# Rescheduling of the input transposes, and of the last batch's output projection and its PSUM banks up to the start of the feed-forward part

A Trainium2 kernel in raw Bass, reviewed for correctness before it was run.

## The reference

~~~python
import numpy as np
import jax
import jax.numpy as jnp
def _softmax(x, axis=-1):
    return jax.nn.softmax(x, axis=axis)
def _gelu(x):
    return jax.nn.gelu(x, approximate=True)
def _silu(x):
    return jax.nn.silu(x)
def _sigmoid(x):
    return jax.nn.sigmoid(x)
def _layernorm(x, axis=-1, eps=1e-05):
    m = jnp.mean(x, axis=axis, keepdims=True)
    v = jnp.var(x, axis=axis, keepdims=True)
    return (x - m) / jnp.sqrt(v + eps)
def _scatter_add(tgt, idx, src, axis=0):
    return tgt.at[idx].add(src)
def _segment_sum(src, seg, n):
    return jax.ops.segment_sum(src, seg, n)
kernel_name = 'mk_seq_postln_d1_jaxref_r4_b56138'
def setup_inputs(seed: int=0):
    np.random.seed(seed)
    _w = jnp.asarray
    def _L0_attn_setup():
        import jax, jax.numpy as jnp
        import numpy as np
        import math
        D_MODEL = 512
        NUM_HEADS = 16
        HEAD_DIM = D_MODEL // NUM_HEADS
        key = jax.random.key(seed)
        k_x, k_wqkv, k_bqkv, k_wo, k_bo = jax.random.split(key, 5)
        B, S = (2, 512)
        scale = 1.0 / math.sqrt(D_MODEL)
        return {'x': jax.random.normal(k_x, (B, S, D_MODEL), dtype=jnp.float32), 'w_qkv': jax.random.normal(k_wqkv, (3 * D_MODEL, D_MODEL), dtype=jnp.float32) * scale, 'b_qkv': jax.random.normal(k_bqkv, (3 * D_MODEL,), dtype=jnp.float32) * 0.01, 'w_out': jax.random.normal(k_wo, (D_MODEL, D_MODEL), dtype=jnp.float32) * scale, 'b_out': jax.random.normal(k_bo, (D_MODEL,), dtype=jnp.float32) * 0.01}
    _L0_attn_in = _L0_attn_setup()
    def _L0_ffn_setup():
        import jax, jax.numpy as jnp
        import numpy as np
        ZERO_POINT = 128.0
        def _dequant(wq, scale):
            return (wq.astype(jnp.float32) - ZERO_POINT) * scale[:, None]
        key = jax.random.key(seed)
        ks = jax.random.split(key, 7)
        H, I = (512, 2048)
        B, S = (2, 512)
        hidden_state = jax.random.normal(ks[0], (B, S, H), dtype=jnp.float32)
        gate_w = jax.random.randint(ks[1], (I, H), 0, 64, dtype=jnp.int32)
        up_w = jax.random.randint(ks[2], (I, H), 0, 64, dtype=jnp.int32)
        down_w = jax.random.randint(ks[3], (H, I), 0, 64, dtype=jnp.int32)
        gate_scale = jax.random.uniform(ks[4], (I,), dtype=jnp.float32) * 0.02
        up_scale = jax.random.uniform(ks[5], (I,), dtype=jnp.float32) * 0.02
        down_scale = jax.random.uniform(ks[6], (H,), dtype=jnp.float32) * 0.02
        return {'hidden_state': hidden_state, 'gate_w': gate_w, 'gate_scale': gate_scale, 'up_w': up_w, 'up_scale': up_scale, 'down_w': down_w, 'down_scale': down_scale}
    _L0_ffn_in = _L0_ffn_setup()
    _d = {'L0_attn_x': _L0_attn_in['x'], 'L0_attn_w_qkv': _L0_attn_in['w_qkv'], 'L0_attn_b_qkv': _L0_attn_in['b_qkv'], 'L0_attn_w_out': _L0_attn_in['w_out'], 'L0_attn_b_out': _L0_attn_in['b_out'], 'L0_ffn_gate_w': _L0_ffn_in['gate_w'], 'L0_ffn_gate_scale': _L0_ffn_in['gate_scale'], 'L0_ffn_up_w': _L0_ffn_in['up_w'], 'L0_ffn_up_scale': _L0_ffn_in['up_scale'], 'L0_ffn_down_w': _L0_ffn_in['down_w'], 'L0_ffn_down_scale': _L0_ffn_in['down_scale']}
    _x0 = _d['L0_attn_x']
    _d['L0_attn_x'] = jax.random.normal(jax.random.fold_in(jax.random.key(seed), 1), (4, 512, 512), dtype=_x0.dtype)
    del _x0
    return _d
def reference(L0_attn_x, L0_attn_w_qkv, L0_attn_b_qkv, L0_attn_w_out, L0_attn_b_out, L0_ffn_gate_w, L0_ffn_gate_scale, L0_ffn_up_w, L0_ffn_up_scale, L0_ffn_down_w, L0_ffn_down_scale):
    def _L0_attn_ref(x, w_qkv, b_qkv, w_out, b_out):
        import jax, jax.numpy as jnp
        import numpy as np
        import math
        D_MODEL = 512
        NUM_HEADS = 16
        HEAD_DIM = D_MODEL // NUM_HEADS
        B, S, D = x.shape
        H, Hd = (NUM_HEADS, HEAD_DIM)
        qkv = jnp.einsum('bsd,ed->bse', x, w_qkv) + b_qkv
        qkv = qkv.reshape(B, S, 3, H, Hd)
        q = jnp.transpose(qkv[:, :, 0], (0, 2, 1, 3))
        k = jnp.transpose(qkv[:, :, 1], (0, 2, 1, 3))
        v = jnp.transpose(qkv[:, :, 2], (0, 2, 1, 3))
        scores = jnp.einsum('bhqd,bhkd->bhqk', q, k) / math.sqrt(Hd)
        causal = jnp.triu(jnp.full((S, S), -jnp.inf, dtype=scores.dtype), k=1)
        scores = scores + causal[None, None]
        attn = jax.nn.softmax(scores, axis=-1)
        out = jnp.einsum('bhqk,bhkd->bhqd', attn, v)
        out = jnp.transpose(out, (0, 2, 1, 3)).reshape(B, S, D)
        return jnp.einsum('bsd,ed->bse', out, w_out) + b_out
    def _L0_ffn_ref(hidden_state, gate_w, gate_scale, up_w, up_scale, down_w, down_scale):
        import jax, jax.numpy as jnp
        import numpy as np
        ZERO_POINT = 128.0
        def _dequant(wq, scale):
            return (wq.astype(jnp.float32) - ZERO_POINT) * scale[:, None]
        Wg = _dequant(gate_w, gate_scale)
        Wu = _dequant(up_w, up_scale)
        Wd = _dequant(down_w, down_scale)
        g = jnp.einsum('bsh,ih->bsi', hidden_state, Wg)
        u = jnp.einsum('bsh,ih->bsi', hidden_state, Wu)
        h = jax.nn.silu(g) * u
        return jnp.einsum('bsi,hi->bsh', h, Wd)
    x = L0_attn_x
    x = _layernorm(x + _L0_attn_ref(x, L0_attn_w_qkv, L0_attn_b_qkv, L0_attn_w_out, L0_attn_b_out), axis=-1)
    x = _layernorm(x + _L0_ffn_ref(x, L0_ffn_gate_w, L0_ffn_gate_scale, L0_ffn_up_w, L0_ffn_up_scale, L0_ffn_down_w, L0_ffn_down_scale), axis=-1)
    return x
_drawn_inputs = setup_inputs
def setup_inputs(seed=0):
    import zlib
    import numpy as np
    out = dict(_drawn_inputs(seed))
    spreads = {}
    factors = {}
    for name, (base, spread) in spreads.items():
        noise = np.random.default_rng([zlib.crc32(name.encode()), seed]).standard_normal(out[name].shape)
        drawn = base * np.exp(spread * noise) if base else spread * noise
        out[name] = jnp.asarray(drawn.astype(out[name].dtype))
    for name, factor in factors.items():
        out[name] = (out[name] * factor).astype(out[name].dtype)
    return out
~~~

## The kernel before

This version passed the check below.

Parts that the change does not touch are left out, as marked.

~~~python
import concourse.bass as bass
from concourse import mybir
from contextlib import ExitStack
from itertools import chain
def postln_block_kernel(nc: bass.Bass, x, w_qkv, b_qkv, w_out, b_out, gate_w, gate_scale, up_w, up_scale,
                        down_w, down_scale, out):
    F32, F32R, I32, U32 = mybir.dt.float32, mybir.dt.float32r, mybir.dt.int32, mybir.dt.uint32
    BF16 = mybir.dt.bfloat16
    ALU, ACT = mybir.AluOpType, mybir.ActivationFunctionType
    P = 128
    B, S, D = x.shape
    HD = 32
    H = D // HD
    I = gate_w.shape[0]
    ND = D // P
    NT = S // P
    NI = I // P
    HG = P // HD
    NG = H // HG
    NE = 3 * D
    QH = NT // 2
    GROUPS = B * NG
    SCALE = float(HD) ** -0.5
    EPS = 1e-5
    ZERO_POINT = 128.0
    EXACT = 257
    FLOOR = -3.0e38
    TPR = 4
    STEPS = 16
    SCORE_STEPS = {0: (0, (2,)), 3: (0, (3,)), 8: (1, (0, 1))}
    PER_GROUP = len(SCORE_STEPS)
    MAX_STEPS = {0: (0, 2, (0, 1, 2, 3)), 3: (0, 3, (0, 1)), 4: (0, 3, (2, 3)),
                 8: (1, 0, (0, 1, 2, 3)), 9: (1, 1, (0, 1)), 10: (1, 1, (2, 3))}
    EXP_STEPS = {1: (0, 2, (0, 1)), 2: (0, 2, (2, 3)), 4: (0, 3, (0, 1)), 5: (0, 3, (2, 3)),
                 9: (1, 0, (0, 1)), 10: (1, 0, (2, 3)), 11: (1, 1, (0, 1)), 13: (1, 1, (2, 3))}
    def tasks_of(hf):
        pairs = [(hf, kb, heads, (QH * hf, QH * hf + 1)) for kb in range(QH * hf + 1) for heads in ((0, 1), (2, 3))]
        return pairs + [(hf, QH * hf + 1, tuple(range(HG)), (QH * hf + 1,))]
    TASKS = tasks_of(0) + tasks_of(1)
    BLOCKS = len(TASKS)
    TASK_STEPS = [0, 0, 2, 8, 8, 10, 10, 12, 12, 15]
    PRODUCTS = [(0, 1), (2,), (3, 4), (5, 6), (7, 8), (9,)]
    PRODUCT_STEPS = [8, 8, 12, 12, STEPS, STEPS]
    INVERSE_STEP = 15
    SLOTS = 6
    X_STEPS = [4, 4, 6, 6]
    W_TILES = [(kind, n) for n in range(2) for kind in "qk"] + [("v", t) for t in range(NT)] + [
        (kind, n) for n in range(2, NG) for kind in "qk"] + [("o", n) for n in range(ND)]
    NW = len(W_TILES)
    W_STEPS = {(0, 4): 8, (0, 7): 9, (1, 2): 12, (1, 4): 10, (1, 7): 11, (1, 9): 13, (1, 13): 14, (2, 2): 15}
    W_ORDER = list(range(8)) + [W_STEPS[at] for at in sorted(W_STEPS)]
    def w_tile(kind, n):
        return W_TILES.index((kind, n))
    def w_row(i):
        kind, n = W_TILES[i]
        return "qkvo".index(kind) * D + n * P
    MM = 3 * ND
    LAST = B - 1
    EVEN = [8, 0, 0, 4, 0, 4, 8, 0, 6, 0, 6, 0, 6, 0, 0, 6]
    def filling(G):
        b, g = divmod(G, NG)
        ahead = [("q", G + 2), ("k", G + 2)] if G + 2 < GROUPS else []
        if G == 0:
            return [("v", 0, t) for t in range(NT)], EVEN
        if G == 1:
            return [("q", 2), ("k", 2), ("q", 3)], [8, 0, 0, 4, 0, 4, 8, 3, 0, 3, 2, 0, 0, 4, 0, 0]
        if G == 2:
            return [("k", 3)] + ahead, [8, 0, 0, 4, 0, 0, 0, 0, 6, 0, 6, 0, 6, 0, 0, 6]
        if g == 0:
            return [("v", b, QH), ("v", b, QH + 1)] + ahead, EVEN
        if g == 1:
            return [("o", b - 1, 0), ("o", b - 1, 1)] + ahead, EVEN
        if g == 3:
            return ([("v", b + 1, 0), ("v", b + 1, 1)] + ahead, EVEN) if b < LAST else ([], [0] * STEPS)
        before = [("o", b - 1, t) for t in range(QH, NT)] if b > 0 else []
        jobs = before + ahead
        counts, skip = list(EVEN), 2 * MM - len(before) * MM
        for s in range(STEPS):
            taken = min(skip, counts[s])
            counts[s], skip = counts[s] - taken, skip - taken
            counts[s] = max(0, min(counts[s], MM * len(jobs) - sum(counts[:s])))
        return jobs, counts
    def tasks_at(s):
        return [i for i in range(BLOCKS) if TASK_STEPS[i] == s]
    def products_at(s):
        return [m for m in range(len(PRODUCTS)) if PRODUCT_STEPS[m] == s]
    def x_at(G, s):
        return [t for t in range(NT) if X_STEPS[t] == s] if G % NG == 2 else []
    FILLING = [filling(G) for G in range(GROUPS)]
    ENDED = {}
    for G, (jobs, counts) in enumerate(FILLING):
        for n, job in enumerate(jobs):
            step = next(s for s in range(STEPS) if sum(counts[:s + 1]) >= MM * (n + 1))
            ENDED.setdefault(G * STEPS + step + 1, []).append(job)
    WORK = 3
    PLACE = {}
    OUT_STEP = 5
    class Banks:
        def __init__(self):
            self.uses, self.ended, self.busy, self.now = [0] * WORK, list(range(-WORK, 0)), {}, 0
        def start(self, job):
            free = [i for i in range(WORK) if i not in self.busy.values()]
            i = min(free, key=lambda n: self.ended[n])
            PLACE[job] = (i, self.uses[i])
            self.uses[i] += 1
            self.busy[job] = i
        def end(self, job):
            self.now += 1
            self.ended[self.busy.pop(job)] = self.now
        def whole(self, *jobs):
            for job in jobs:
                self.start(job)
                self.end(job)
        def part(self, jobs, done, count):
            for n in range(done, done + count):
                if n % MM == 0:
                    self.start(jobs[n // MM])
                if n % MM == MM - 1:
                    self.end(jobs[n // MM])
    banks = Banks()
    banks.whole(("x", 0, 0), ("w", 0), ("x", 0, 1), ("x", 0, 2), ("x", 0, 3), ("w", 1), ("q", 0), ("k", 0), ("w", 2),
                ("w", 3), ("q", 1), ("w", 4), ("w", 5), ("k", 1), ("w", 6), ("w", 7))
    for G, (jobs, counts) in enumerate(FILLING):
        for s in range(STEPS):
            for i in tasks_at(s):
                banks.whole(("t", G, i))
            for t in x_at(G, s):
                banks.whole(("x", G // NG + 1, t))
            if (G, s) in W_STEPS:
                banks.whole(("w", W_STEPS[G, s]))
            if s == INVERSE_STEP:
                banks.whole(("r", G))
            banks.part(jobs, sum(counts[:s]), counts[s])
    for t in range(QH):
        PLACE["o", B - 1, t] = (WORK + t, 0)
    for t in range(QH, NT):
        banks.start(("o", B - 1, t))
    for t in range(QH, NT):
        banks.end(("o", B - 1, t))
    y1_dram = nc.dram_tensor("y1_scratch", (B * S, D), F32, kind="Internal").ap()
    gate_short = nc.dram_tensor("gate_short", (I, D), BF16, kind="Internal").ap()
    up_short = nc.dram_tensor("up_short", (I, D), BF16, kind="Internal").ap()
    down_short = nc.dram_tensor("down_short", (D, I), BF16, kind="Internal").ap()
    x_v = x.rearrange("b (t p) d -> b p t d", p=P)
    y1_v = y1_dram.rearrange("(b t p) d -> b p t d", p=P, t=NT)
    out_v = out.rearrange("b (t p) d -> b p t d", p=P)
    assert NI // TPR == B
# ... lines 148 to 152 left out
    FIRST_PIECES = [("g", 0), ("u", 0), ("g", 1), ("u", 1), ("d", 0, 0), ("d", 0, 1)]
    def pieces_at(i, short=False):
        first = [("d", 0, 2), ("d", 0, 3)] if i == 0 else []
        ahead = [("g", i + 2), ("u", i + 2)] if i + 2 < NI else []
        r, t = i // TPR + 1, i % TPR
        if r == NI // TPR:
            return first + ahead + [("y", t)]
        if short:
            return first + ahead + ([("d", r, 2 * t - NT), ("d", r, 2 * t - NT + 1)] if t >= QH else [])
        return first + ahead + [("d", r, t)]
    PIECES = FIRST_PIECES + [p for i in range(NI) for p in pieces_at(i)]
    WEIGHTS = [p for p in PIECES if p[0] != "y"]
    SHORT_PIECES = FIRST_PIECES + [p for i in range(NI) for p in pieces_at(i, True)]
    SHORT_WEIGHTS = [p for p in SHORT_PIECES if p[0] != "y"]
    INTS = 2
    HIDS = NT
    HELD = [NI - 1, NI - 5, NI - 6, NI - 10]
    MORE_FIRST, KEPT_FIRST = HELD[-1], NI - HIDS
    LEVEL_FRONT, LEVEL_INVERSE, LEVEL_PROBS = 40, 16, 24
    SHIFTS = 2
    CHUNKS = NI // TPR
    TURNS = list(range(9)) + [("y", 0)] + list(range(9, 12)) + [("y", 2)] + list(range(12, NI))
    LOADS = len(scan_v) * B
    PER_SCAN = 2
    SCAN_FIRST = 2
    SCAN_AT = [(SCAN_FIRST, 10), (SCAN_FIRST, 14)] + [(SCAN_FIRST + n, s) for n in range(1, LOADS) for s in (6, 14)]
# ... lines 179 to 181 left out
    with ctx:
        def sb(name, shape, dt=F32, where=ctx):
            return where.enter_context(nc.sbuf_tensor(name, shape, dt))
        def sem(name):
            return ctx.enter_context(nc.semaphore(name))
# ... lines 187 to 230 left out
        P_WIDTH = [(qb + 1) * P for qb in range(NT)]
# ... lines 232 to 253 left out
        SPARE = D - 2 * NI
# ... lines 255 to 261 left out
        ffn.close()
        raw = ExitStack()
        sb("ahead_of_weights", [P, 2 * HIDS * S + ND * S + (NT + INTS + 1) * D + 3 * ND * TPR * P + 2 * NI + SPARE], F32, raw)
        gateT_wide = sb("gateT_wide", [P, ND, I], F32, raw)
        upT_wide = sb("upT_wide", [P, ND, I], F32, raw)
        downT_wide = sb("downT_wide", [P, NI, D], F32, raw)
        raw.close()
        exact_weights, wide_weights = (gateT, upT, downT), (gateT_wide, upT_wide, downT_wide)
        bank = [ctx.enter_context(nc.psum_tensor(f"bank{i}", [P, 512], F32)) for i in range(8)]
        score, work, pv_acc = bank[0:HG], bank[HG:HG + WORK] + bank[0:QH], bank[HG + WORK]
        gate_acc, up_acc, down_acc = bank[0:4:2], bank[1:4:2], bank[4:8]
        piece_bank = [gate_acc[1], up_acc[1]]
        consts_ready = sem("consts_ready")
        pool_step = sem("pool_step")
        act_warm = sem("act_warm")
        bias_qk_loaded = sem("bias_qk_loaded")
        bias_v_loaded = sem("bias_v_loaded")
        bias_o_loaded = sem("bias_o_loaded")
        x_first = [sem(f"x_first{t}") for t in range(NT)]
        w_loaded = [sem(f"w_loaded{i}") for i in range(NW)]
        w_hi_done = sem("w_hi_done")
        x_loaded = sem("x_loaded")
        z_loaded = sem("z_loaded")
        res_ready = sem("res_ready")
        work_full = [sem(f"work_full{i}") for i in range(WORK + QH)]
        work_drained = [sem(f"work_drained{i}") for i in range(WORK + QH)]
        x_hi_done = sem("x_hi_done")
        score_full = [sem(f"score_full{j}") for j in range(HG)]
        max_done = sem("max_done")
        exp_done = sem("exp_done")
        inv_done = sem("inv_done")
        inv_widened = sem("inv_widened")
        pv_full = sem("pv_full")
        normed = sem("normed")
        att_hi_done = sem("att_hi_done")
# ... lines 297 to 337 left out
        def wait_alone(eng, sem, value):
            value = eng.to_reg(value) if not isinstance(value, int) else value
            eng.wait_ge(consts_ready, 1)
            eng.wait_ge(sem, value)
        def turns_of(ahead):
            return TURNS if ahead else list(range(NI))
        def piece_place(piece, weights):
            gateT, upT, downT = weights
            kind, n = piece[:2]
            if kind == "g":
                return gateT[:, :, n * P:(n + 1) * P]
            if kind == "u":
                return upT[:, :, n * P:(n + 1) * P]
            if kind == "d":
                return downT[:, TPR * n:TPR * (n + 1), piece[2] * P:(piece[2] + 1) * P]
            return yT_next[:, n, :].rearrange("p (t q) -> p t q", t=NT)
        def first_bank(i):
            return 1 if i == 0 else 0
        def hid_place(b, i):
            if isinstance(b, int) and b == LAST and MORE_FIRST <= i < KEPT_FIRST:
                return hid_hi_more[:, i - MORE_FIRST, :], hid_lo_more[:, i - MORE_FIRST, :]
            return hid_hi[:, i % HIDS, :], hid_lo[:, i % HIDS, :]
        def full_by(n, weights):
            return n + 1 if weights is wide_weights else sum(piece[0] == "y" for piece in PIECES[:n + 1])
        def piece_evicted(piece, order=WEIGHTS):
            if piece[0] == "y":
                return yT_kept, piece[1] + 1
            return fw_placed, order.index(piece) + 1
        def wait_full(eng, *job):
            i, n = PLACE[job]
            eng.wait_ge(work_full[i], n + 1)
        def wait_drained(eng, *job):
            i, n = PLACE[job]
            eng.wait_ge(work_drained[i], n + 1)
        def bank_of(*job):
            return work[PLACE[job][0]]
        def drained_of(*job):
            return work_drained[PLACE[job][0]]
        def evict_task(eng, G, i, copy):
            wait_full(eng, "t", G, i)
            copy(probsT[:, (G * BLOCKS + i) % SLOTS, :], bank_of("t", G, i)[:, :]).then_inc(drained_of("t", G, i), 1)
        def residual(b):
            return scan_buf if b == LAST else z_tok
        block = ctx.enter_context(nc.Block())
        @block.sync
        def _(sp):
# ... lines 384 to 417 left out
            def load_scan(n):
# ... lines 419 to 422 left out
                sp.dma_start(scan_buf[:, :, :].bitcast(I32),
                             scan_v[n % len(scan_v)][n // len(scan_v)]).then_inc(scan_loaded, 16)
            def load_short(r):
                sp.wait_ge(short_ready[r], 48)
# ... lines 427 to 436 left out
            for G in range(GROUPS):
# ... lines 438 to 445 left out
                if g == 3 and b > 0:
                    if b == LAST:
                        wait_full(sp, "o", LAST - 1, NT - 1)
                        load_short(0)
                    else:
# ... lines 451 to 453 left out
            for j in range(HG):
                sp.wait_ge(score_full[j], GROUPS * PER_GROUP)
            with nc.allow_non_contiguous_dma(reason="a scale per partition"):
                sp.dma_start(g_scale[:, :], gate_scale.rearrange("(c p) -> p c", p=P)).then_inc(scales_loaded, 16)
# ... lines 458 to 492 left out
        def _(pool):
# ... lines 494 to 517 left out
            def widen_inverse(G):
                wait_alone(pool, inv_done, 2 * (G + 1))
                nc.gpsimd.tensor_copy(inv_wide[:, :, :, :], inv_sum[:, :, :].unsqueeze(3).broadcast_to(
                    (P, NT, HG, HD))).then_inc(inv_widened, 1)
            def add_bias(b):
                pool.wait_ge(bias_o_loaded, 16)
# ... lines 524 to 536 left out
            def store_third():
                for t in range(NT):
                    pool.wait_ge(y1_done, (LAST - 1) * NT + t + 1)
                    nc.gpsimd.dma_start(y1_v[LAST - 1][:, t, :], z_tok[:, t, :]).then_inc(third_stored, 16)
            def choose_path():
                pool.wait_ge(scan_rows_done, 1)
                nc.gpsimd.tensor_reduce(scan_top[:, :], scan_rows[:, :], mybir.AxisListType.XYZWC, ALU.max).then_inc(scan_top_done, 1)
                pool.wait_ge(scan_top_done, 1)
                nc.gpsimd.tensor_scalar(wide_flag[:, :], scan_top[:, :], 0.0, None, ALU.is_gt).then_inc(scan_done, 1)
            for G in range(GROUPS):
                b, g = divmod(G, NG)
# ... lines 548 to 565 left out
            for j in range(HG):
                pool.wait_ge(score_full[j], GROUPS * PER_GROUP)
            for m in range(len(WEIGHTS)):
                if m >= INTS:
# ... lines 570 to 576 left out
            for t in range(NT):
# ... lines 578 to 580 left out
                if t < QH:
                    pool.wait_ge(rstd2_done, LAST + t + 1)
                    nc.gpsimd.tensor_scalar(z_tok[:, t, :], z_tok[:, t, :], ln_mv[:, t, 0:1], ln_rstd[:, t:t + 1],
                                            ALU.subtract, ALU.mult).then_inc(out_done, 1)
        @block.scalar
        def _(act):
# ... lines 587 to 598 left out
            def exponential(G, qb, j):
                act.wait_ge(max_done, (G * NT + qb) * HG + j + 1)
                nc.scalar.activation(probs[qb][:, j, :], probs[qb][:, j, :], ACT.Exp, bias=neg_max[:, qb, j:j + 1],
                                     scale=-1.0, accum_out=row_sum[:, qb, j:j + 1]).then_inc(exp_done, 1)
# ... lines 603 to 673 left out
            def evict_piece(n, weights):
# ... lines 675 to 685 left out
                nc.scalar.activation(piece_place(PIECES[n], weights),
                                     piece_bank[n % 2][:, :].rearrange("p (c e) -> p c e", c=TPR),
                                     ACT.Copy).then_inc(piece_evicted(PIECES[n])[0], 1)
            def gate_out(b, i, bank):
                act.wait_ge(gate_full, b * NI + i + 1)
                nc.scalar.activation(silu[:, i % 2, :], bank[:, :], ACT.Silu,
                                     scale=g_scale[:, i:i + 1]).then_inc(silu_done, 1)
            def hidden_hi(b, i):
                act.wait_ge(hid_done, b * NI + i + 1)
                nc.scalar.activation(hid_place(b, i)[0], hid[:, i % 2, :], ACT.Copy).then_inc(hid_hi_done, 1)
            def y_hi(b, c):
# ... lines 697 to 700 left out
            def first_batch(weights):
                for n in range(len(FIRST_PIECES)):
                    if n == 0:
                        wait_full(act, "k", GROUPS - 1)
                    if FIRST_PIECES[n] == ("d", 0, 0):
                        wait_full(act, "o", B - 1, NT - 1)
# ... lines 707 to 749 left out
        def _(dve):
# ... lines 751 to 763 left out
            def queries_or_keys(kind, G):
                wait_full(dve, kind, G)
                chunk = "qk".index(kind) * NG + G % NG
                nc.vector.tensor_scalar((q_sb, k_sb)["qk".index(kind)][G % 2][:, :], bank_of(kind, G)[:, :],
                                        bias_qk[:, chunk:chunk + 1], None, ALU.add).then_inc(drained_of(kind, G), 1)
            def values(b, t):
                wait_full(dve, "v", b, t)
                nc.vector.tensor_tensor(v_tok[b % 2][:, t, :], bank_of("v", b, t)[:, :], bias_v[:, :],
                                        ALU.add).then_inc(drained_of("v", b, t), 1)
            def tile_max(G, qb, j):
                w = P_WIDTH[qb]
                first = P_WIDTH[0] if qb == 1 else 0
                dve.wait_ge(score_full[j], G * PER_GROUP + max(qb - 1, 0) + 1)
                nc.vector.tensor_tensor_reduce(
                    out=probs[qb][:, j, :], in0=score[j][:, first:first + w], in1=causal[:, S - w:S], scale=-SCALE, scalar=-FLOOR,
                    op0=ALU.add, op1=ALU.min, accum_out=neg_max[:, qb, j:j + 1]).then_inc(max_done, 1)
            def inverse_sum(G, hf):
                qbs = slice(QH * hf, QH * (hf + 1))
                dve.wait_ge(exp_done, (G * NT + QH * (hf + 1)) * HG)
                nc.vector.reciprocal(inv_sum[:, qbs, :], row_sum[:, qbs, :]).then_inc(inv_done, 1)
            def normalise(G):
                wait_drained(dve, "r", G)
                dve.wait_ge(pv_full, G + 1)
                nc.vector.tensor_tensor(attT[:, :], pv_acc[:, :], attT[:, :], ALU.mult).then_inc(normed, 1)
            def statistics(b, t, stat, mv):
                nc.vector.bn_stats(ln_stat[:, t, :], z_tok[:, t, :]).then_inc(stat, 1)
                wait_alone(dve, stat, b * NT + t + 1)
                nc.vector.bn_aggr(ln_mv[:, t, :], ln_stat[:, t, :]).then_inc(mv, 1)
            def variance(b, mv, var):
                dve.wait_ge(mv, (b + 1) * NT)
                nc.vector.tensor_scalar(ln_var[:, :], ln_mv[:, :, 1], EPS, None, ALU.add).then_inc(var, 1)
            def apply_norm(b, t, rstd, done):
                dve.wait_ge(rstd, b + 1)
# ... lines 797 to 837 left out
            for G in range(GROUPS):
                b, g = divmod(G, NG)
                if G == GROUPS - 1:
                    dve.wait_ge(scanned, LOADS * PER_SCAN)
                    nc.vector.tensor_reduce(scan_rows[:, :], scan_sums[:, :], mybir.AxisListType.X, ALU.max).then_inc(scan_rows_done, 1)
                for s in range(STEPS):
                    for job in ENDED.get(G * STEPS + s, []):
# ... lines 845 to 868 left out
            for t in range(NT):
                outputs(B - 1, t)
                output_statistics(B - 1, t)
            def hidden(b, i, bank):
                dve.wait_ge(up_full, b * NI + i + 1)
                dve.wait_ge(silu_done, b * NI + i + 1)
                nc.vector.scalar_tensor_tensor(out=hid[:, i % 2, :], in0=bank[:, :], scalar=u_scale[:, i:i + 1],
                                               in1=silu[:, i % 2, :], op0=ALU.mult, op1=ALU.mult).then_inc(hid_done, 1)
                dve.wait_ge(hid_hi_done, b * NI + i + 1)
                hi, lo = hid_place(b, i)
# ... lines 879 to 884 left out
            def drain_down(b, t):
                dve.wait_ge(down_full, LAST * NI + t + 1 if isinstance(b, int) and b == LAST else (b + 1) * NI)
                nc.vector.tensor_tensor(d_scaled[:, t, :], down_acc[t][:, :], d_scale[:, :], ALU.mult).then_inc(d_done, 1)
            def add_residual(b, t):
# ... lines 889 to 909 left out
            def ffn_batch(b, ahead):
                steps = finish(b - 1)
                for n, i in enumerate(turns_of(ahead)):
                    if not isinstance(i, tuple):
                        hidden(b, i, up_acc[n % 2])
                        next(steps, None)
                if ahead:
                    y_lo(b)
# ... lines 918 to 921 left out
            ffn_batch(B - 1, False)
            dve.wait_ge(r_loaded, LAST * 16 + 16)
            for t in range(NT):
                drain_down(LAST, t)
                add_residual(LAST, t)
                dve.wait_ge(mv2_done, LAST * NT + t + 1)
                nc.vector.tensor_scalar(ln_var[:, t:t + 1], ln_mv[:, t, 1:2], EPS, None, ALU.add).then_inc(var2_done, 1)
            dve.wait_ge(out_done, LAST * NT + QH)
            for t in range(QH, NT):
                apply_norm(LAST + t, t, rstd2_done, out_done)
        @block.tensor
        def _(pe):
            pe.wait_ge(consts_ready, 1)
            def bank_for(*job):
                i, n = PLACE[job]
                if n > 0:
                    pe.wait_ge(work_drained[i], n)
                return work[i]
            def full_of(*job):
                return work_full[PLACE[job][0]]
            def transpose_weights(i):
                pe.wait_ge(w_loaded[i], 16)
                acc = bank_for("w", i)
                for c in range(ND):
                    last = nc.tensor.transpose(acc[:, c * P:(c + 1) * P], w_stage[:, i, c * P:(c + 1) * P], ident[:, :])
                last.then_inc(full_of("w", i), 1)
            def transpose_x(b, t):
                if b == 0:
                    pe.wait_ge(x_first[t], 16)
                elif t == 0:
                    pe.wait_ge(x_loaded, b * 16)
                acc = bank_for("x", b, t)
# ... lines 954 to 956 left out
            def project(kind, G):
                b, g = divmod(G, NG)
                if g == 0 and kind == "q" and b > 0:
                    for t in range(NT):
# ... lines 961 to 968 left out
                for at, (c, n) in enumerate(order):
# ... lines 970 to 979 left out
                    last = nc.tensor.matmul(acc[:, :], w[:, c, e], xT[:, c, :], start=at == 0, stop=at == MM - 1)
                    if at == MM - 1:
                        last.then_inc(full_of(kind, G), 1)
                    yield
# ... lines 984 to 996 left out
                        yield
            def project_out(b, t):
                if b == 0 and t == 0:
                    for n in range(ND):
                        wait_drained(pe, "w", w_tile("o", n))
                acc = bank_for("o", b, t)
                tok = slice(t * P, (t + 1) * P)
                att_hi, att_lo = attT_hi[b % 2], attT_lo[b % 2]
                for c in range(NG):
                    if t == 0:
                        pe.wait_ge(att_ready, b * NG + c + 1)
                    for n, (a, w) in enumerate(((att_hi, wT_hi), (att_hi, wT_lo), (att_lo, wT_hi))):
                        last = nc.tensor.matmul(acc[:, :], a[:, c, tok], w[:, c, NE:NE + D], start=c == 0 and n == 0,
                                                stop=c == NG - 1 and n == 2)
                        if c == NG - 1 and n == 2:
                            last.then_inc(full_of("o", b, t), 1)
                        yield
            def products(job):
                if job[0] in "qk":
                    return project(*job)
                return project_values(*job[1:]) if job[0] == "v" else project_out(*job[1:])
            def scores(G, qbs):
                if qbs[0] == 0:
                    wait_drained(pe, "q", G)
                    wait_drained(pe, "k", G)
                if G > 0 or qbs[0] > 0:
                    pe.wait_ge(max_done, (G * NT + qbs[0]) * HG)
                first = 0
                for qb in qbs:
                    w = P_WIDTH[qb]
                    for j in range(HG):
                        rows = slice(j * HD, (j + 1) * HD)
                        last = nc.tensor.matmul(score[j][:, first:first + w], q_sb[G % 2][rows, qb * P:(qb + 1) * P],
                                                k_sb[G % 2][rows, 0:w], start=True, stop=True)
                        if qb == qbs[-1]:
                            last.then_inc(score_full[j], 1)
                    first += w
            def transpose_task(G, i):
                hf, kb, heads, qbs = TASKS[i]
                if i == 0 or TASKS[i - 1][0] != hf:
                    pe.wait_ge(exp_done, (G * NT + QH * hf + 1) * HG + HG // 2)
                elif i == 1 or TASKS[i - 2][0] != hf:
                    pe.wait_ge(exp_done, (G * NT + QH * hf + 2) * HG)
                acc = bank_for("t", G, i)
                blocks = [(j, qb) for j in heads for qb in qbs]
# ... lines 1042 to 1084 left out
            for n, kind in enumerate("qk"):
# ... lines 1086 to 1088 left out
                transpose_weights(2 * n + 5)
            outs = [project_out(B - 1, t) for t in range(NT)]
            for G in range(GROUPS):
                b, g = divmod(G, NG)
                jobs, counts = FILLING[G]
                between_tasks = chain(*(products(job) for job in jobs))
                for s in range(STEPS):
                    for m in products_at(STEPS) if s == 0 and G > 0 else ():
                        weighted_values(G - 1, m)
                    if s in SCORE_STEPS:
                        for m in products_at(s):
                            weighted_values(G, m)
                        ahead, qbs = SCORE_STEPS[s]
                        if G + ahead < GROUPS:
                            scores(G + ahead, qbs)
                    if G == GROUPS - 1 and s == OUT_STEP:
                        for t in range(QH):
                            pe.wait_ge(max_done, (G * NT + NT - 1) * HG + t + 1)
                            for _ in range(MM - 3):
                                next(outs[t])
                    for i in tasks_at(s):
                        transpose_task(G, i)
                    for t in x_at(G, s):
                        transpose_x(b + 1, t)
                    if (G, s) in W_STEPS:
                        transpose_weights(W_STEPS[G, s])
                    if s == INVERSE_STEP:
                        transpose_inverse(G)
                    for m in products_at(s) if s not in SCORE_STEPS else ():
                        weighted_values(G, m)
                    for _ in range(counts[s]):
                        next(between_tasks)
                for _ in between_tasks:
                    pass
            for m in products_at(STEPS):
                weighted_values(GROUPS - 1, m)
            for t in range(QH, NT):
                for _ in range(MM - 3):
                    next(outs[t])
            for out_t in outs:
                for _ in out_t:
                    pass
            def ffn(weights, form):
                w_gate, w_up, w_down = weights
                short = weights is exact_weights
                order = SHORT_WEIGHTS if short else WEIGHTS
                def transpose_y(b, c, acc):
                    if c == 0:
                        pe.wait_ge(y_loaded, b * 16)
                    for t in range(NT):
                        last = nc.tensor.transpose(acc[:, t * P:(t + 1) * P], x_tok[:, t, c * P:(c + 1) * P], ident[:, :])
                    return last
                def transpose_piece(n):
                    piece = PIECES[n]
                    if short and piece[0] != "y":
                        return
                    if n >= 2 and (not short or PIECES[n - 2][0] == "y"):
                        pe.wait_ge(*piece_evicted(PIECES[n - 2], order))
                    acc = piece_bank[n % 2]
                    if piece[0] == "y":
                        transpose_y(1, piece[1], acc).then_inc(piece_full, 1)
                        return
                    m = WEIGHTS.index(piece)
                    pe.wait_ge(fw_shifted, m + 1)
                    for c in range(TPR):
                        last = nc.tensor.transpose(acc[:, c * P:(c + 1) * P], w_shift[:, m % SHIFTS, c * P:(c + 1) * P],
# ... lines 1155 to 1171 left out
                    return nc.tensor.matmul(down_acc[t][:, :], form(lo[:, tok]), w_down[:, i, :], start=False,
                                            stop=i == NI - 1)
                def down(b, i):
                    pe.wait_ge(hid_ready, b * NI + i + 1)
                    if i == 0:
                        pe.wait_ge(d_done, b * NT + 1)
                        if isinstance(b, int) and b == 0:
                            for t in range(NT):
                                wait_drained(pe, "o", B - 1, t)
                            pe.wait_ge(normed, GROUPS)
                    if isinstance(b, int) and b == LAST:
                        for t in range(NT):
                            if i < HELD[t]:
                                down_block(b, i, t)
                        return
                    down_tiles(b, i, range(NT))
                def down_tiles(b, i, tiles):
                    for t in tiles:
                        last = down_block(b, i, t)
                        if t == NT - 1:
                            last.then_inc(down_full, 1)
                pe.wait_ge(max_done, GROUPS * NT * HG)
                n = 0
                for piece in FIRST_PIECES:
                    transpose_piece(n)
                    n += 1
                for i in range(NI):
                    if i == 1:
                        for t in range(QH):
                            wait_drained(pe, "o", B - 1, t)
                    if i >= 2:
                        pe.wait_ge(hid_done, i)
                    if i == 0 and not short:
                        pe.wait_ge(*piece_evicted(PIECES[n - 1]))
                        pe.wait_ge(*piece_evicted(PIECES[n - 2]))
                    gate_up(0, i, first_bank(i), lambda c: [wait_drained(pe, "x", B, t) for t in range(NT)] if c == 0 else None)
                    if i == 0 and not short:
                        pe.wait_ge(hid_done, 1)
                    for piece in pieces_at(i)[:-1]:
                        transpose_piece(n)
                        n += 1
                    if i >= 1:
                        r, t = divmod(i - 1, TPR)
                        pe.wait_ge(*piece_evicted(("d", r, t if short else ND - 1), order))
                        down(0, i - 1)
                    transpose_piece(n)
                    n += 1
# ... lines 1219 to 1221 left out
                def ffn_batch(b, ahead):
                    turns = turns_of(ahead)
                    for n, i in enumerate(turns):
                        if n >= 2:
                            before = turns[n - 2]
                            if isinstance(before, tuple):
                                pe.wait_ge(yT_kept, b * ND + before[1] + 2)
                            else:
                                pe.wait_ge(hid_done, b * NI + before + 1)
                        if isinstance(i, tuple):
                            for c in (i[1], i[1] + 1):
# ... lines 1233 to 1247 left out
                ffn_batch(B - 1, False)
                pe.wait_ge(hid_ready, LAST * NI + NI - 1)
                for i in range(HELD[-1], HELD[1]):
                    down_block(LAST, i, NT - 1)
                pe.wait_ge(hid_ready, LAST * NI + NI)
                for t in range(NT):
                    for i in range(HELD[t] if t < NT - 1 else HELD[1], NI):
# ... lines 1255 to 1262 left out
_INS = ['L0_attn_x', 'L0_attn_w_qkv', 'L0_attn_b_qkv', 'L0_attn_w_out', 'L0_attn_b_out', 'L0_ffn_gate_w',
        'L0_ffn_gate_scale', 'L0_ffn_up_w', 'L0_ffn_up_scale', 'L0_ffn_down_w', 'L0_ffn_down_scale']
def kernel(**inputs):
# ... lines 1266 to 1271 left out
    for name in _INS:
        a = _np.ascontiguousarray(inputs[name])
        arrays[f"in_{name}_dram"] = a
        args.append(nc.dram_tensor(f"in_{name}_dram", a.shape, _mybir.dt.from_np(a.dtype), kind="ExternalInput").ap())
    shape = inputs['L0_attn_x'].shape
    args.append(nc.dram_tensor("out_0_dram", shape, _mybir.dt.float32, kind="ExternalOutput").ap())
# ... lines 1278 to 1281 left out
~~~

## The change

The input transposes of each next batch move to earlier, more evenly spread steps, and the filler matmuls of those groups are recut to run among them. In the last attention group the score banks are free once the last maxima are read, so they join the pool of work banks. Two output projections (tiles 2 and 3) then start early in ordinary work banks, while most of the remaining transposes use the score banks. The feed-forward part begins in banks 0 and 1, which the late projections avoid, so its first gate and up products need not wait for the output drains.

~~~diff
--- before.py
+++ after.py
@@ -42,9 +42,10 @@
     PRODUCTS = [(0, 1), (2,), (3, 4), (5, 6), (7, 8), (9,)]
     PRODUCT_STEPS = [8, 8, 12, 12, STEPS, STEPS]
     INVERSE_STEP = 15
     SLOTS = 6
-    X_STEPS = [4, 4, 6, 6]
+    X_STEPS = [1, 2, 5, 6]
+    X_FIRST = [2, 4, 5, 6]
     W_TILES = [(kind, n) for n in range(2) for kind in "qk"] + [("v", t) for t in range(NT)] + [
         (kind, n) for n in range(2, NG) for kind in "qk"] + [("o", n) for n in range(ND)]
     NW = len(W_TILES)
     W_STEPS = {(0, 4): 8, (0, 7): 9, (1, 2): 12, (1, 4): 10, (1, 7): 11, (1, 9): 13, (1, 13): 14, (2, 2): 15}
@@ -56,51 +57,47 @@
         return "qkvo".index(kind) * D + n * P
     MM = 3 * ND
     LAST = B - 1
     EVEN = [8, 0, 0, 4, 0, 4, 8, 0, 6, 0, 6, 0, 6, 0, 0, 6]
+    AMONG_X = [4, 4, 0, 4, 0, 4, 8, 0, 6, 0, 6, 0, 6, 0, 0, 6]
     def filling(G):
         b, g = divmod(G, NG)
         ahead = [("q", G + 2), ("k", G + 2)] if G + 2 < GROUPS else []
         if G == 0:
             return [("v", 0, t) for t in range(NT)], EVEN
         if G == 1:
             return [("q", 2), ("k", 2), ("q", 3)], [8, 0, 0, 4, 0, 4, 8, 3, 0, 3, 2, 0, 0, 4, 0, 0]
         if G == 2:
-            return [("k", 3)] + ahead, [8, 0, 0, 4, 0, 0, 0, 0, 6, 0, 6, 0, 6, 0, 0, 6]
+            return [("k", 3)] + ahead, [8, 4, 0, 0, 0, 0, 0, 0, 6, 0, 6, 0, 6, 0, 0, 6]
         if g == 0:
             return [("v", b, QH), ("v", b, QH + 1)] + ahead, EVEN
         if g == 1:
             return [("o", b - 1, 0), ("o", b - 1, 1)] + ahead, EVEN
         if g == 3:
             return ([("v", b + 1, 0), ("v", b + 1, 1)] + ahead, EVEN) if b < LAST else ([], [0] * STEPS)
-        before = [("o", b - 1, t) for t in range(QH, NT)] if b > 0 else []
-        jobs = before + ahead
-        counts, skip = list(EVEN), 2 * MM - len(before) * MM
-        for s in range(STEPS):
-            taken = min(skip, counts[s])
-            counts[s], skip = counts[s] - taken, skip - taken
-            counts[s] = max(0, min(counts[s], MM * len(jobs) - sum(counts[:s])))
-        return jobs, counts
+        before = [("o", b - 1, t) for t in range(QH, NT)]
+        return (before + ahead, AMONG_X) if b < LAST else (before, AMONG_X[:8] + [0] * (STEPS - 8))
     def tasks_at(s):
         return [i for i in range(BLOCKS) if TASK_STEPS[i] == s]
     def products_at(s):
         return [m for m in range(len(PRODUCTS)) if PRODUCT_STEPS[m] == s]
     def x_at(G, s):
-        return [t for t in range(NT) if X_STEPS[t] == s] if G % NG == 2 else []
+        return [t for t in range(NT) if (X_STEPS if G > NG else X_FIRST)[t] == s] if G % NG == 2 else []
     FILLING = [filling(G) for G in range(GROUPS)]
     ENDED = {}
     for G, (jobs, counts) in enumerate(FILLING):
         for n, job in enumerate(jobs):
             step = next(s for s in range(STEPS) if sum(counts[:s + 1]) >= MM * (n + 1))
             ENDED.setdefault(G * STEPS + step + 1, []).append(job)
     WORK = 3
     PLACE = {}
-    OUT_STEP = 5
+    OUT_STEP, EARLY, LATE = 5, (QH, QH + 1), (0, 1)
     class Banks:
         def __init__(self):
-            self.uses, self.ended, self.busy, self.now = [0] * WORK, list(range(-WORK, 0)), {}, 0
-        def start(self, job):
-            free = [i for i in range(WORK) if i not in self.busy.values()]
+            self.uses, self.ended, self.busy, self.now = [0] * (WORK + HG), list(range(-WORK - HG, 0)), {}, 0
+            self.count = WORK
+        def start(self, job, among=None):
+            free = [i for i in among or range(self.count) if i not in self.busy.values()]
             i = min(free, key=lambda n: self.ended[n])
             PLACE[job] = (i, self.uses[i])
             self.uses[i] += 1
             self.busy[job] = i
@@ -121,8 +118,12 @@
     banks.whole(("x", 0, 0), ("w", 0), ("x", 0, 1), ("x", 0, 2), ("x", 0, 3), ("w", 1), ("q", 0), ("k", 0), ("w", 2),
                 ("w", 3), ("q", 1), ("w", 4), ("w", 5), ("k", 1), ("w", 6), ("w", 7))
     for G, (jobs, counts) in enumerate(FILLING):
         for s in range(STEPS):
+            if G == GROUPS - 1 and s == OUT_STEP:
+                for t in EARLY:
+                    banks.start(("o", B - 1, t))
+                banks.count = WORK + HG
             for i in tasks_at(s):
                 banks.whole(("t", G, i))
             for t in x_at(G, s):
                 banks.whole(("x", G // NG + 1, t))
@@ -130,13 +131,11 @@
                 banks.whole(("w", W_STEPS[G, s]))
             if s == INVERSE_STEP:
                 banks.whole(("r", G))
             banks.part(jobs, sum(counts[:s]), counts[s])
-    for t in range(QH):
-        PLACE["o", B - 1, t] = (WORK + t, 0)
-    for t in range(QH, NT):
-        banks.start(("o", B - 1, t))
-    for t in range(QH, NT):
+    for t in LATE:
+        banks.start(("o", B - 1, t), [i for i in range(WORK + HG) if i not in (WORK, WORK + 1)])
+    for t in range(NT):
         banks.end(("o", B - 1, t))
     y1_dram = nc.dram_tensor("y1_scratch", (B * S, D), F32, kind="Internal").ap()
     gate_short = nc.dram_tensor("gate_short", (I, D), BF16, kind="Internal").ap()
     up_short = nc.dram_tensor("up_short", (I, D), BF16, kind="Internal").ap()
@@ -267,9 +266,9 @@
         downT_wide = sb("downT_wide", [P, NI, D], F32, raw)
         raw.close()
         exact_weights, wide_weights = (gateT, upT, downT), (gateT_wide, upT_wide, downT_wide)
         bank = [ctx.enter_context(nc.psum_tensor(f"bank{i}", [P, 512], F32)) for i in range(8)]
-        score, work, pv_acc = bank[0:HG], bank[HG:HG + WORK] + bank[0:QH], bank[HG + WORK]
+        score, work, pv_acc = bank[0:HG], bank[HG:HG + WORK] + bank[0:HG], bank[HG + WORK]
         gate_acc, up_acc, down_acc = bank[0:4:2], bank[1:4:2], bank[4:8]
         piece_bank = [gate_acc[1], up_acc[1]]
         consts_ready = sem("consts_ready")
         pool_step = sem("pool_step")
@@ -282,10 +281,10 @@
         w_hi_done = sem("w_hi_done")
         x_loaded = sem("x_loaded")
         z_loaded = sem("z_loaded")
         res_ready = sem("res_ready")
-        work_full = [sem(f"work_full{i}") for i in range(WORK + QH)]
-        work_drained = [sem(f"work_drained{i}") for i in range(WORK + QH)]
+        work_full = [sem(f"work_full{i}") for i in range(WORK + HG)]
+        work_drained = [sem(f"work_drained{i}") for i in range(WORK + HG)]
         x_hi_done = sem("x_hi_done")
         score_full = [sem(f"score_full{j}") for j in range(HG)]
         max_done = sem("max_done")
         exp_done = sem("exp_done")
@@ -351,9 +350,9 @@
             if kind == "d":
                 return downT[:, TPR * n:TPR * (n + 1), piece[2] * P:(piece[2] + 1) * P]
             return yT_next[:, n, :].rearrange("p (t q) -> p t q", t=NT)
         def first_bank(i):
-            return 1 if i == 0 else 0
+            return 1 if i == 1 else 0
         def hid_place(b, i):
             if isinstance(b, int) and b == LAST and MORE_FIRST <= i < KEPT_FIRST:
                 return hid_hi_more[:, i - MORE_FIRST, :], hid_lo_more[:, i - MORE_FIRST, :]
             return hid_hi[:, i % HIDS, :], hid_lo[:, i % HIDS, :]
@@ -935,9 +934,13 @@
             def bank_for(*job):
                 i, n = PLACE[job]
                 if n > 0:
                     pe.wait_ge(work_drained[i], n)
+                elif i >= WORK:
+                    pe.wait_ge(max_done, (GROUPS * NT - 1) * HG + i - WORK + 1)
                 return work[i]
+            def wait_at_rest(i):
+                pe.wait_ge(work_drained[i], banks.uses[i])
             def full_of(*job):
                 return work_full[PLACE[job][0]]
             def transpose_weights(i):
                 pe.wait_ge(w_loaded[i], 16)
@@ -1002,9 +1005,9 @@
                 acc = bank_for("o", b, t)
                 tok = slice(t * P, (t + 1) * P)
                 att_hi, att_lo = attT_hi[b % 2], attT_lo[b % 2]
                 for c in range(NG):
-                    if t == 0:
+                    if t == 0 or b == LAST:
                         pe.wait_ge(att_ready, b * NG + c + 1)
                     for n, (a, w) in enumerate(((att_hi, wT_hi), (att_hi, wT_lo), (att_lo, wT_hi))):
                         last = nc.tensor.matmul(acc[:, :], a[:, c, tok], w[:, c, NE:NE + D], start=c == 0 and n == 0,
                                                 stop=c == NG - 1 and n == 2)
@@ -1101,12 +1104,12 @@
                         ahead, qbs = SCORE_STEPS[s]
                         if G + ahead < GROUPS:
                             scores(G + ahead, qbs)
                     if G == GROUPS - 1 and s == OUT_STEP:
-                        for t in range(QH):
-                            pe.wait_ge(max_done, (G * NT + NT - 1) * HG + t + 1)
-                            for _ in range(MM - 3):
-                                next(outs[t])
+                        for heads in (2, 1):
+                            for t in EARLY:
+                                for _ in range(3 * heads):
+                                    next(outs[t])
                     for i in tasks_at(s):
                         transpose_task(G, i)
                     for t in x_at(G, s):
                         transpose_x(b + 1, t)
@@ -1121,9 +1124,9 @@
                 for _ in between_tasks:
                     pass
             for m in products_at(STEPS):
                 weighted_values(GROUPS - 1, m)
-            for t in range(QH, NT):
+            for t in LATE:
                 for _ in range(MM - 3):
                     next(outs[t])
             for out_t in outs:
                 for _ in out_t:
@@ -1141,8 +1144,10 @@
                 def transpose_piece(n):
                     piece = PIECES[n]
                     if short and piece[0] != "y":
                         return
+                    if n < 2:
+                        wait_at_rest(WORK + 2 + n)
                     if n >= 2 and (not short or PIECES[n - 2][0] == "y"):
                         pe.wait_ge(*piece_evicted(PIECES[n - 2], order))
                     acc = piece_bank[n % 2]
                     if piece[0] == "y":
@@ -1177,8 +1182,10 @@
                         pe.wait_ge(d_done, b * NT + 1)
                         if isinstance(b, int) and b == 0:
                             for t in range(NT):
                                 wait_drained(pe, "o", B - 1, t)
+                            for n in range(WORK):
+                                wait_at_rest(n)
                             pe.wait_ge(normed, GROUPS)
                     if isinstance(b, int) and b == LAST:
                         for t in range(NT):
                             if i < HELD[t]:
@@ -1195,19 +1202,21 @@
                 for piece in FIRST_PIECES:
                     transpose_piece(n)
                     n += 1
                 for i in range(NI):
-                    if i == 1:
-                        for t in range(QH):
-                            wait_drained(pe, "o", B - 1, t)
-                    if i >= 2:
+                    if i < 2:
+                        wait_at_rest(WORK + 2 * i)
+                        wait_at_rest(WORK + 2 * i + 1)
+                    if i == 2:
+                        pe.wait_ge(hid_done, 1)
+                    if i > 2:
                         pe.wait_ge(hid_done, i)
-                    if i == 0 and not short:
+                    if i == 1 and not short:
                         pe.wait_ge(*piece_evicted(PIECES[n - 1]))
                         pe.wait_ge(*piece_evicted(PIECES[n - 2]))
                     gate_up(0, i, first_bank(i), lambda c: [wait_drained(pe, "x", B, t) for t in range(NT)] if c == 0 else None)
-                    if i == 0 and not short:
-                        pe.wait_ge(hid_done, 1)
+                    if i == 1 and not short:
+                        pe.wait_ge(hid_done, 2)
                     for piece in pieces_at(i)[:-1]:
                         transpose_piece(n)
                         n += 1
                     if i >= 1:
~~~

## The check

The check is the build for the chip, then a run in the instruction-level simulator with its race detector on. The run must end, and the outputs must be finite and agree with the reference within bounds. The ways it can end:

A. it passes
B. a data race: two accesses to the same memory (SBUF, PSUM or DRAM) that nothing orders, a PSUM bank conflict among them
C. a semaphore race: a wait that different increments can meet, or an increment or clear that is not ordered with a wait and can change what the wait sees
D. deadlock or hang: instructions wait on each other for ever, whether the build finds the cycle, the simulator stops, or the run times out
E. NaN or inf turns up in an output or on the way
F. wrong values: finite, but they differ from the reference by more than the check allows
G. a read of memory that was never written or still holds another tile's data, or an access out of bounds
H. the build refuses the kernel: no space, an operand or instruction that the hardware rules do not allow, or a check of the builder such as low-precision accumulation
I. the chip stops the program with an error

## The review, before the run

**Filler counts.** `AMONG_X` sums to 48, which is four jobs of `MM` = 12. Its first eight entries sum to 24, which matches the two `before` jobs of G=14. The G=2 list sums to 36 for three jobs. `("k", 3)` now ends at step 1, so `ENDED` drains it at step 2.

**xT overwrite.** `x(b+1, t)` lands in xT while batch b may still be projecting.
- For G=6, 10 and 14, the last q and k of batch b finish in the group before, so steps 1 and 2 are safe.
- In G=2, `k3` still reads xT during steps 0 and 1. `X_FIRST` starts at step 2, behind it in PE order.
- The next batch's q starts at step 8, after x3 at step 6. `project` has its own loop of per-tile waits there.

**Bank rotation.** The `Banks` simulation follows PE order: early outs, tasks, x, w, r, fill. For G=14, calling the work banks a, b and c:
- Steps 0 to 3: t0→a, t1→b, o2→c, x0→a, t2→b, x1→a.
- Steps 5 and 6: x2→b, o3→a, x3→c.

Each reuse needs only an earlier drain. x1 at step 2 needs x0 drained, which holds if the unseen eviction loops lag by at most about one step. In G=2 step 2, t2, x0 and w15 take three different banks.

**Last group.** t0→a, t1→b, t2→c, then early o2→a and o3→b. With seven banks the rest follows:
- t3→3, t4→4, t5→5, t6→6, t7→c, t8→3, t9→4, r→5.
- `LATE`, excluding work banks 3 and 4: o0→6, o1→c.

The first use of a score bank waits `max_done` ≥ 252 + j + 1. That is exactly `tile_max(15, 3, j)`, the last reader of that bank. Later uses wait on `work_drained`. No `scores` call follows, because `G + ahead < GROUPS` fails.

**Early projections.** Tile 2 now runs before tile 0, so `if t == 0 or b == LAST` is needed, and it is present. The split of 6+6 then 3+3 matmuls reaches c=2 and `att_ready` ≥ 15. The earlier version already waited for that value at this step, so no new cycle appears. Completion order is still o0 to o3, so `wait_full(act, "o", B - 1, NT - 1)` still means all four are done.

**Hand-over to the feed-forward part, exact path.** Weights are 0 to 63, so this path should run.
- i=0 uses banks 0 and 1 after `wait_at_rest(3)` and `wait_at_rest(4)`, which are t8 and t9 drained (two uses each).
- i=1 uses banks 2 and 3 after rest 5 and 6, which are r and o0 drained.
- i=2 returns to banks 0 and 1 and waits `hid_done` ≥ 1. That covers the gate and up reads of i=0, and also `silu[:, 0]`, which `gate_out(0, 2)` overwrites.
- i=3 waits for 3.
- The y transposes come much later on banks 2 and 3, after `hid_done` has passed 2.
- `down(0, 0)` waits for the four o drains, rest 0 to 2 and `normed`, so banks 4 to 7 are quiet.

`banks.uses` is final before PE code is emitted. Every job must drain exactly once, which `bank_for` already relied on.

**Wide path.** `hid_done` ≥ 2 before the pieces of i=1 could hang if ScalarE put those evictions before `hidden_hi(0, 0)`. That order is not shown, and these inputs should not take this path.

**Other.** Four more semaphores should fit. All matmul shapes and accumulation orders are unchanged, so numerics are the same. Each open accumulation of a projection owns its bank.

**Least trust.** The unseen ScalarE and VectorE eviction order for x at steps 1 and 2 deserves the least trust. A lag of two steps on VectorE, placed behind `tile_max` at step 3, would close a cycle. Next is a hidden use of banks by the feed-forward part that does not go through `first_bank`.

Chances: A 80, B 6, C 2, D 7, E 1, F 2, G 1, H 1, I 0.

Forecast: A

## The result

The version passed the check. It also gave the right result on a Trainium2 chip.

## An earlier try

An earlier version of this change read memory that it had not written, or went out of bounds:

~~~text
RuntimeError: Attempt to read data for sbuf tensor hid_hi (id: 53) accessed memory that's potentially conflicting with
  - attT_hi1 (line 183, 
~~~

From that version to this one:

~~~diff
--- before.py
+++ after.py
@@ -1177,20 +1177,20 @@
                     return nc.tensor.matmul(down_acc[t][:, :], form(lo[:, tok]), w_down[:, i, :], start=False,
                                             stop=i == NI - 1)
                 def down(b, i):
                     pe.wait_ge(hid_ready, b * NI + i + 1)
                     if i == 0:
                         pe.wait_ge(d_done, b * NT + 1)
                         if isinstance(b, int) and b == 0:
                             for t in range(NT):
                                 wait_drained(pe, "o", B - 1, t)
-                            for i in range(WORK):
-                                wait_at_rest(i)
+                            for n in range(WORK):
+                                wait_at_rest(n)
                             pe.wait_ge(normed, GROUPS)
                     if isinstance(b, int) and b == LAST:
                         for t in range(NT):
                             if i < HELD[t]:
                                 down_block(b, i, t)
                         return
                     down_tiles(b, i, range(NT))
                 def down_tiles(b, i, tiles):
                     for t in tiles:
~~~

## Which parts matter

Each of these was run through the same check:

- the change without its part at lines 1006 to 1125 (from `if t == 0:`) of the kernel before: deadlocked ("DeadlockException: Deadlock detected! / simulate(): machine quiescent with 16 timeline(s) still parked — deadlock: /   core 0 I-1536: parked on SemWait { wait: SyncWait { sync_type: semaphore, id: 134, ant_name: Some("work_full4"), wait_mode: sem_ge_imm, wait_value: Some(1), wait_reg: None }, receive_overhead_ns: 8 }")
- the change without its part at lines 1145 to 1209 (from `if n >= 2 and (not short or PIECES[n - 2][0] == "y"):`) of the kernel before: passed the check

## Why

**The bank plan and the TensorE order agree.** `PLACE` is filled while Python replays the TensorE order, and `bank_for` turns each reuse of a bank, and each first use of a score bank, into a wait. In group 15, call the ordinary work banks a, b and c. Tasks t0, t1 and t2 take a, b and c, then `EARLY = (QH, QH + 1)` starts o2 in a and o3 in b at step 5. With seven banks, t3 to t6 take work banks 3 to 6 and t7 takes c. t8 and t9 take 3 and 4, and the inverse takes 5. `LATE` puts o0 in 6 as that bank's second use, and o1 in c.

**The run without lines 1006 to 1125 shows what a mismatch does.** There TensorE emits o0 at step 5, while the plan still gives o0 the entry (6, 1). `bank_for` makes TensorE wait for `work_drained[6]` to reach 1, which is the drain of t6. In TensorE's own code this wait stands at step 5. The transpose t4 stands later, at step 8, and t6 at step 10.

TensorE therefore waits for a drain whose fill it has yet to issue. The tool names a waiter on `work_full4` for value 1. By the count above, that is the first use of work bank 4, the eviction of t4. The message names only one of 16 parked timelines. That TensorE is the holder comes from counting, not from the message.

**Score banks as work banks.** A first use waits `pe.wait_ge(max_done, (GROUPS * NT - 1) * HG + i - WORK + 1)`, which is 252 + j + 1 for score bank j. That is the increment of `tile_max(15, 3, j)`, the bank's last reader. The transposes t3 and t4 also wait in `transpose_task` for `exp_done` 254 and 256, and `exponential` first waits for `max_done`, so for t3 to t6 the same readers are already covered there (a version without the new wait: not run).

**Tile 2 ahead of tile 0.** `if t == 0 or b == LAST:` gives each last-batch projection its own wait on `att_ready`. Without it, no wait shown would order all of the early tiles' reads of the attention output behind its writer (this line alone: not run).

**The start of the feed-forward part.** The version without lines 1145 to 1209 also passed, so the new `wait_at_rest` calls are not what keeps this check green. The restored code waits for o0 and o1 at `i == 1`, which covers `bank[3]` (work bank 6), where o0 lay. The late projections' last matmuls wait for `att_ready` 16. That should lie behind `normalise(15)`, which waits for the inverse's drain and `pv_full`, and so behind t8 and t9, though parts of that chain are left out above. In `down`, the rests of banks 0 to 2 repeat the waits for o1, o2 and o3, the last users of c, a and b.

**The earlier try.** It wrote `for i in range(WORK):` inside `down(b, i)`. Python rebinds the parameter, so in `down(0, 0)` the later `down_tiles(b, i, range(NT))` ran with i = 2. TensorE had waited only for `hid_ready` 1, and `hid_hi` slot 2 was not yet written. The message names `attT_hi1` as potentially conflicting memory. Renaming the variable to `n` is the whole repair.

**Not settled.** No run isolates the new `X_STEPS`, `X_FIRST` and `AMONG_X`. Their safety rests on the full pass and on counting. Nothing shown says that the wide-weight path was executed, and there `wait_at_rest(WORK + 2 + n)` and the `hid_done` waits may be needed.

## On a chip

By the Trainium skill's page "PSUM — Partial Sum Buffer" the chip does not arbitrate two engines in one bank and quadrant but raises an error and may return wrong data. Here the chip run was also right; what stays open includes other timings and the wide-weight path, which nothing shown says was executed.

## The review in hindsight

The forecast was right. The deciding step was replaying `Banks` with real numbers to o0→6 and o1→c and matching that against the emitted TensorE order. The run without lines 1006 to 1125 deadlocked on just this agreement, and its `work_full4` value of 1 fits the review's t4→4.

The review closed the feed-forward hand-over with `wait_at_rest(3)`, `wait_at_rest(4)` and "rest 0 to 2". What it said of them was right, but it did not ask whether other waits already imply them. The run without them passed. That rests 0 to 2 repeat the waits on o1, o2 and o3 follows from the review's own bank table. The place it trusted least, the x transposes at steps 1 and 2, held in the full run but was not tested alone.

## What to carry to other kernels

When a bank plan is computed by replaying the instruction order in Python, move the plan and the emission together. If only one moves, an engine can wait for a drain whose fill stands later in its own code.

In build-time code, check that a new inner loop does not reuse a parameter name. Here a rebound `i` made the matmuls after the loop read an unwritten slot.

A wait that looks essential may be implied by others, so find the chain that really orders the accesses before crediting it.
